# A change to a kernel

A Trainium2 kernel in raw Bass. Each change is traced through the code before it is run; then its result is given, and at the end why.

## The inputs

The reference program's inputs, by name, type and shape:

~~~text
L0_attn_x: float32 [8, 512, 128]
L0_attn_W_write: float32 [128, 128]
L0_attn_W_gate: float32 [1, 128]
L0_attn_W_out: float32 [128, 128]
L0_attn_W_beta: float32 [1, 128]
L0_attn_W_alpha: float32 [1, 128]
L0_attn_dt_bias: float32 [1]
L0_attn_A_log: float32 [1]
L0_ffn_Wqkv: float32 [6, 128, 3072]
L0_ffn_q_scale: float32 [6, 64]
L0_ffn_k_scale: float32 [6, 64]
L0_ffn_Wo: float32 [6, 1024, 128]
L0_ffn_ln_g: float32 [6, 128]
L0_ffn_ln_b: float32 [6, 128]
L0_ffn_W1: float32 [6, 128, 682]
L0_ffn_b1: float32 [6, 682]
L0_ffn_W2: float32 [6, 341, 128]
L0_ffn_b2: float32 [6, 128]
L1_attn_wq: float32 [128, 1, 128]
L1_attn_wk: float32 [128, 1, 128]
L1_attn_wv: float32 [128, 1, 128]
L1_attn_wo: float32 [1, 128, 128]
L1_ffn_Wg: float32 [128, 8]
L1_ffn_bg: float32 [8]
L1_ffn_W1: float32 [8, 128, 512]
L1_ffn_b1: float32 [8, 512]
L1_ffn_W2: float32 [8, 512, 128]
L1_ffn_b2: float32 [8, 128]
L2_attn_Wqk: float32 [128, 128]
L2_attn_bqk: float32 [128]
L2_attn_Wv: float32 [128, 128]
L2_attn_bv: float32 [128]
L2_attn_gamma: float32 [2, 128]
L2_attn_beta: float32 [2, 128]
L2_attn_rel_emb: float32 [32, 1]
L2_ffn_router_w: float32 [128, 8]
L2_ffn_router_b: float32 [8]
L2_ffn_W1: float32 [8, 128, 512]
L2_ffn_b1: float32 [8, 512]
L2_ffn_W2: float32 [8, 512, 128]
L2_ffn_b2: float32 [8, 128]
L3_attn_Wq: float32 [128, 128]
L3_attn_bq: float32 [128]
L3_attn_Wk: float32 [128, 128]
L3_attn_bk: float32 [128]
L3_attn_Wv: float32 [128, 128]
L3_attn_bv: float32 [128]
L3_attn_Wo: float32 [128, 128]
L3_attn_bo: float32 [128]
L3_ffn_Wg: float32 [8, 128]
L3_ffn_W1: float32 [8, 128, 512]
L3_ffn_b1: float32 [8, 512]
L3_ffn_W2: float32 [8, 512, 128]
L3_ffn_b2: float32 [8, 128]
~~~

## The kernel

This version passes the check below. Parts that the changes do not touch are left out, as marked.

~~~python
import math
import numpy as np
import concourse.bass as bass
from concourse import mybir
from contextlib import ExitStack
F32 = mybir.dt.float32
F32R = mybir.dt.float32r
BF16 = mybir.dt.bfloat16
I32 = mybir.dt.int32
ALU = mybir.AluOpType
ACT = mybir.ActivationFunctionType
AX = mybir.AxisListType.X
P = 128
SEQS = 8
TOKENS = 512
# ... lines 16 to 18 left out
class Phase:
# ... lines 20 to 22 left out
    def sb(self, name, shape, dtype=F32):
        return self.ctx.enter_context(self.nc.sbuf_tensor(f"{self.name}_{name}", shape, dtype))
    def ps(self, name, shape, dtype=F32):
        return self.ctx.enter_context(self.nc.psum_tensor(f"{self.name}_{name}", shape, dtype))
    def sem(self, name):
        s = self.nc.alloc_semaphore(f"{self.name}_{name}")
        self.sems.append(s)
        return s
def run_phase(nc, name, body):
    with ExitStack() as ctx:
        ph = Phase(nc, name, ctx)
# ... lines 34 to 36 left out
class Normaliser:
    def __init__(self, nc, ph, g, banks, x_hat=None):
        self.nc, self.g, self.turned = nc, g, banks
# ... lines 40 to 44 left out
        self.wait_taken, self.stats_ready, self.aggregated, self.var_ready, self.rstd_ready, self.x_hat_ready, self.turned_ready, self.xh_ready = (
            ph.sem(f"ln_{n}") for n in ("wait_taken", "stats_ready", "aggregated", "var_ready", "rstd_ready", "x_hat_ready", "turned_ready", "xh_ready"))
# ... lines 47 to 49 left out
    def finished(self, eng):
        eng.wait_ge(self.xh_ready, SEQS + 2)
    def vector(self, dve):
        nc, g, at = self.nc, self.g, self.at
        with dve.Fori(1, SEQS // 2 + 1) as pair:
            def tile(i, t):
                return g.X[:, bass.ds(pair * 2 + (i - 2), 1), t * P:(t + 1) * P]
# ... lines 57 to 68 left out
            for i in range(2):
                dve.wait_ge(self.rstd_ready, at(pair, i))
                dve.wait_ge(self.turned_ready, at(pair, i))
                dve.sem_inc(self.wait_taken, 1)
                for t in range(TILES):
                    last = nc.vector.tensor_scalar(self.x_hat[:, i, t * P:(t + 1) * P].unsqueeze(1), tile(i, t),
                                                   self.mean_var[:, i, t, 0:1], self.rstd[:, i, t:t + 1], ALU.subtract, ALU.mult)
                last.then_inc(self.x_hat_ready, 1)
        self.finished(dve)
    def gpsimd(self, pool):
        nc, g, at = self.nc, self.g, self.at
        with pool.Fori(1, SEQS // 2 + 1) as pair:
            for i in range(2):
                pool.wait_ge(self.var_ready, at(pair, i))
                nc.gpsimd.tensor_tensor(self.rstd[:, i], self.var_eps[:, i], g.minus_half[:, 0:TILES], ALU.pow).then_inc(self.rstd_ready, 1)
        self.finished(pool)
    def tensor(self, pe):
        nc, g, at = self.nc, self.g, self.at
        pe.sem_inc(self.turned_ready, 2)
        with pe.Fori(1, SEQS // 2 + 1) as pair:
            for i in range(2):
                pe.wait_ge(self.x_hat_ready, at(pair, i))
                pe.wait_ge(self.xh_ready, at(pair, i))
                for t in range(TILES):
                    last = nc.tensor.transpose(self.turned[i][:, t * P:(t + 1) * P], self.x_hat[:, i, t * P:(t + 1) * P], g.ident[:])
                last.then_inc(self.turned_ready, 1)
        self.finished(pe)
    def scalar(self, act):
        nc, g, at = self.nc, self.g, self.at
        act.sem_inc(self.xh_ready, 2)
        with act.Fori(1, SEQS // 2 + 1) as pair:
            for i in range(2):
                act.wait_ge(self.turned_ready, at(pair, i) + 2)
                act.sem_inc(self.wait_taken, 1)
                nc.scalar.copy(g.XH[:, bass.ds(pair * 2 + (i - 2), 1), :], self.turned[i][:].unsqueeze(1)).then_inc(self.xh_ready, 1)
        self.finished(act)
def moe_phase(nc, g, name, w, gelu, top2):
    E, FC = 8, 4
    TOKEN_TILES = SEQS * TILES
# ... lines 108 to 119 stand in the diff
        wg = ph.sb("wg", [P, E])
        wg_rows = ph.sb("wg_rows", [E, P])
        bg = ph.sb("bg", [P, E])
        not_less = ph.sb("not_less", [P, P])
        ones = ph.sb("ones", [P, P])
        count = ph.sb("count", [P, P])
        row_id = ph.sb("row_id", [P, 1 + 2 * TOKEN_TILES])
        spare = ph.sb("spare", [P, g.SPARE])
        stats = ph.sb("stats", [P, TOKEN_TILES, 6])
# ... lines 129 to 133 left out
        score = ph.sb("score", [P, TOKEN_TILES, E])
        tmp = ph.sb("tmp", [P, TOKEN_TILES, E])
        tmp2 = ph.sb("tmp2", [P, TOKEN_TILES, E])
        small = ph.sb("small", [P, 8, TOKEN_TILES])
        pick = ph.sb("pick", [P, E, NT])
        keep = ph.sb("keep", [P, E, NT])
        upto = ph.sb("upto", [P, E, NT])
        place = ph.sb("place", [P, E, NT])
        per = ph.sb("per", [P, 4, E])
        per_i = ph.sb("per_i", [P, E], I32)
        pos_i = ph.sb("pos_i", [P, 3, NT], I32)
        pos = ph.sb("pos", [P, 3, NT])
        at_row = ph.sb("at_row", [P, NT, P], BF16)
        at_col = ph.sb("at_col", [P, NT, NJ], BF16)
        row_of = ph.sb("row_of", [P, NT, 2, NJ], BF16)
        part_listed = ph.sb("part_listed", [P, NJ])
        whole_listed = ph.sb("whole_listed", [P, NJ])
        listed = ph.sb("listed", [P, NJ])
        take = ph.sb("take", [P, NJ], I32)
        put = ph.sb("put", [P, NJ], I32)
# ... lines 154 to 178 stand in the diff
            return g.y_rows[1 + tile * P:1 + (tile + n) * P, :].rearrange("(t p) d -> p t d", p=P)
        def token(t):
            return g.X[:, t // TILES, (t % TILES) * P:(t % TILES + 1) * P]
        SPAN = NT // CHUNKS
        TABLES = {ACT.Gelu: "gelu_and_others", ACT.Gelu_apprx_tanh: "gelu_apprx_tanh_and_others"}
        def of(s):
            return slice(s * TILES, (s + 1) * TILES)
        def fetch_back(eng, k):
            for i in range(BUFS):
                eng.wait_ge(sent[i], 16 * len(range(i, NJ, BUFS)))
            for s in range(SEQS):
                eng.dma_start(back[k][:, of(s), :], y_rows(k * TOKEN_TILES + s * TILES, TILES)).then_inc(returned[k][s], 16)
        with nc.Block() as block:
            @block.sync
            def _(sp):
# ... lines 194 to 204 left out
                sp.dma_start(w1[:].rearrange("p e b f -> p e (b f)"), w["w1"].rearrange("e d f -> d e f")).then_inc(q["w1_loaded"], 16)
                for s in range(SEQS):
                    sp.wait_ge(q["rows_ready"], s + 1)
                    sp.dma_start(x_rows(s * TILES, TILES), rows[:, of(s), :]).then_inc(q["rows_stored"], 16)
# ... lines 209 to 212 left out
            def _(act):
                for s in range(SEQS):
                    act.wait_ge(q["shift_ready"], s + 1)
                    for t in range(s * TILES, (s + 1) * TILES):
                        last = nc.scalar.activation(rows[:, t, :], token(t), ACT.Identity, bias=shift[:, t:t + 1], scale=rstd[:, t:t + 1])
                    last.then_inc(q["rows_ready"], 1)
                if top2:
                    act.wait_ge(q["step"], 3)
                    nc.scalar.activation(score[:], tmp[:], ACT.Exp).then_inc(q["exp_ready"], 1)
                nc.scalar.preload_act_table_set(TABLES[gelu])
                act.wait_ge(q["small_loaded"], SMALL_LOADS)
                for c in range(CHUNKS):
# ... lines 225 to 253 stand in the diff
                    for b in range(FC):
                        last = nc.scalar.activation(hid[:, j % 2, b, :], bank[:, 2 + j % 4, b * P:(b + 1) * P], gelu, bias=b1[:, bass.ds(e * FC + b, 1)])
                    last.then_inc(q["gelu_done"], 1)
                if top2:
                    fetch_back(act, 1)
                    for s in range(SEQS):
                        act.wait_ge(returned[1][s], 16)
                        for t in range(s * TILES, (s + 1) * TILES):
                            at = back[1][:, t, :]
                            last = nc.scalar.activation(at, at, ACT.Identity, scale=small[:, 7, t:t + 1])
                        last.then_inc(q["weighed"], 1)
            @block.tensor
            def _(pe):
                def turn_rows(s):
                    pe.wait_ge(q["rows_ready"], s + 1)
                    if s >= 2:
                        pe.wait_ge(q["xh_ready"], s - 1)
                    for t in range(TILES):
                        last = nc.tensor.transpose(bank[:, s % 2, t * P:(t + 1) * P], rows[:, s * TILES + t, :], g.ident[:])
                    last.then_inc(q["turned"], 1)
                turn_rows(0)
                pe.wait_ge(q["small_loaded"], SMALL_LOADS)
                if wg_by_expert:
                    nc.tensor.transpose(bank[:, LISTS, 0:E], wg_rows[:], g.ident[0:E, 0:E]).then_inc(q["router_turned"], 1)
                def logits(s):
                    if wg_by_expert and s == 0:
                        pe.wait_ge(q["router_ready"], 1)
                    pe.wait_ge(q["xh_ready"], s + 1)
                    for t in range(s * TILES, (s + 1) * TILES):
                        last = nc.tensor.matmul(bank[:, LOGITS, t * E:(t + 1) * E], g.XH[:, s, (t % TILES) * P:(t % TILES + 1) * P], wg[:], start=True, stop=True)
# ... lines 284 to 289 left out
                pe.wait_ge(q["pick_ready"], 1)
                picked = pick[:].rearrange("p e t -> p (e t)")
                nc.tensor.matmul(bank[:, TOTALS, 0:NT * E], ones[:], picked, start=True, stop=True).then_inc(q["ranked"], 1)
                nc.tensor.matmul(bank[:, RANKS, 0:NT * E], not_less[:], picked, start=True, stop=True).then_inc(q["ranked"], 1)
                for t in range(NT):
                    if t % (NT // CHUNKS) == 0:
                        pe.wait_ge(q["lists_ready"], t // (NT // CHUNKS) + 1)
                        pe.wait_ge(q["row_of_ready"], t // (NT // CHUNKS) + 1)
                        pe.wait_ge(q["parts_ready"], t // (NT // CHUNKS) + 1)
# ... lines 299 to 323 stand in the diff
                    for b in range(FC):
# ... lines 325 to 337 stand in the diff
                    pool.wait_ge(q["var_ready"], s + 1)
                    nc.gpsimd.tensor_tensor(rstd[:, of(s)], var_eps[:, of(s)], g.minus_half[:, 0:TILES], ALU.pow).then_inc(q["rstd_ready"], 1)
                pool.wait_ge(q["small_loaded"], SMALL_LOADS)
                for c in range(CHUNKS):
                    part = slice(c * SPAN, (c + 1) * SPAN)
                    pool.wait_ge(q["cols_ready"], c + 1)
                    nc.gpsimd.tensor_tensor(row_of[:, part, 0, :], at_col[:, part, :], row_id[:, 1 + c * SPAN:1 + (c + 1) * SPAN].unsqueeze(2).to_broadcast([P, SPAN, NJ]), ALU.mult).then_inc(q["row_of_ready"], 1)
# ... lines 345 to 354 stand in the diff
                                                 made[:, j % BUFS, :], None).then_inc(sent[j % BUFS], 16)
                for j in range(AHEAD):
                    fetch(j)
                pool.wait_ge(q["put_ready"], 1)
                for j in range(NJ):
                    if j + AHEAD < NJ:
                        fetch(j + AHEAD)
                    send(j)
            @block.vector
            def _(dve):
# ... lines 365 to 375 left out
                def row_shift(s):
                    dve.wait_ge(q["rstd_ready"], s + 1)
                    nc.vector.scalar_tensor_tensor(shift[:, of(s)], mean_var[:, of(s), 0], -1.0, rstd[:, of(s)], ALU.mult, ALU.mult).then_inc(q["shift_ready"], 1)
                def copy_rows(s):
                    dve.wait_ge(q["turned"], s + 1)
                    nc.vector.tensor_copy(g.XH[:, s, :], bank[:, s % 2, :]).then_inc(q["xh_ready"], 1)
                row_stats(0)
                row_variance(0)
                for s in range(1, SEQS):
# ... lines 385 to 387 left out
                    if s == 4:
# ... lines 389 to 391 left out
                        if wg_by_expert:
                            dve.wait_ge(q["router_turned"], 1)
                            nc.vector.tensor_copy(wg[:], bank[:, LISTS, 0:E]).then_inc(q["router_ready"], 1)
# ... lines 395 to 405 left out
                def spread(row):
                    return small[:, row, :].unsqueeze(2).to_broadcast([P, TOKEN_TILES, E])
                def first_of(src, row, onehot):
                    done(nc.vector.tensor_tensor(tmp[:], src, spread(row), ALU.is_equal))
                    done(nc.vector.tensor_tensor(tmp[:], tmp[:], g.rank8[:].unsqueeze(1).to_broadcast([P, TOKEN_TILES, E]), ALU.mult))
# ... lines 411 to 442 left out
                done(nc.vector.tensor_tensor_scan(upto[:].rearrange("p e t -> p (e t)"), keep[:].rearrange("p e t -> p (e t)"),
                                                  bank[:, TOTALS, 0:NT * E], 0.0, ALU.mult, ALU.add))
# ... lines 445 to 447 left out
                done(nc.vector.tensor_tensor_scan(per[:, 1, :], ones[:, 0:E], per[:, 0, :], 0.0, ALU.mult, ALU.add))
                done(nc.vector.tensor_tensor(per[:, 2, :], per[:, 1, :], per[:, 0, :], ALU.subtract))
                done(nc.vector.tensor_scalar(per[:, 3, :], per[:, 2, :], float(P), None, ALU.mult))
                dve.wait_ge(q["ranked"], 2)
                done(nc.vector.tensor_tensor(place[:], bank[:, RANKS, 0:NT * E].rearrange("p (e t) -> p e t", e=E), upto[:], ALU.add))
                done(nc.vector.tensor_tensor(place[:], place[:], per[:, 3, :].unsqueeze(2).to_broadcast([P, E, NT]), ALU.add))
# ... lines 454 to 459 left out
                for c in range(CHUNKS):
                    part = slice(c * SPAN, (c + 1) * SPAN)
                    nc.vector.tensor_tensor(at_col[:, part, :], count[:, 0:NJ].unsqueeze(1).to_broadcast([P, SPAN, NJ]),
                                            pos[:, 1, part].unsqueeze(2).to_broadcast([P, SPAN, NJ]), ALU.is_equal).then_inc(q["cols_ready"], 1)
                    nc.vector.tensor_tensor(at_row[:, part, :], count[:].unsqueeze(1).to_broadcast([P, SPAN, P]),
                                            pos[:, 2, part].unsqueeze(2).to_broadcast([P, SPAN, P]), ALU.is_equal).then_inc(q["lists_ready"], 1)
                done(nc.vector.tensor_tensor(past[:], count[:, 0:NJ].unsqueeze(2).to_broadcast([P, NJ, E]),
                                             per[:, 1, :].unsqueeze(1).to_broadcast([P, NJ, E]), ALU.is_ge))
                done(nc.vector.tensor_reduce(owner_f[:, 0, :], past[:], AX, ALU.add))
                done(nc.vector.tensor_scalar(owner_f[:, 1, :], owner_f[:, 0, :], float(E - 1), None, ALU.min))
                done(nc.vector.tensor_copy(owner[:], owner_f[:, 1, :]))
                dve.sem_inc(q["owner_ready"], 1)
                dve.wait_ge(q["listed_done"], 1)
                done(nc.vector.tensor_copy(part_listed[:], bank[:, LISTS, 0:NJ]))
                done(nc.vector.tensor_tensor(whole_listed[:], bank[:, LISTS, NJ:2 * NJ], part_listed[:], ALU.add))
                lists = whole_listed[:]
                if top2:
                    done(nc.vector.tensor_scalar(listed[:], lists, float(TOKEN_TILES * P), -float(TOKEN_TILES * P), ALU.is_gt, ALU.mult))
                    done(nc.vector.tensor_tensor(take[:], listed[:], lists, ALU.add))
                else:
                    done(nc.vector.tensor_copy(take[:], lists))
                dve.sem_inc(q["take_ready"], 1)
# ... lines 482 to 513 stand in the diff
                        for t in range(s * TILES, (s + 1) * TILES):
                            last = nc.vector.scalar_tensor_tensor(token(t), back[0][:, t, :], small[:, 6, t:t + 1], token(t), ALU.mult, ALU.add)
                        done(last)
                        dve.wait_ge(q["weighed"], s + 1)
                    done(nc.vector.tensor_tensor(g.X[:, s, :], g.X[:, s, :], back[CHOICES - 1][:, of(s), :].rearrange("p t d -> p (t d)"), ALU.add))
    run_phase(nc, name, body)
def softmax_attention_phase(nc, g, name, w, causal_only):
    rope = causal_only
    Q_BANK, ROT_BANK, K_BANK, SCORE, TURNED, OUT = 0, 1, 2, (3, 4), 5, (6, 7)
    def body(ph):
# ... lines 524 to 555 left out
        bank = ph.ps("bank", [P, 8, TOKENS])
        names = ["loaded", "rot_ready", "stats_ready", "aggregated", "var_ready", "rstd_ready", "shift_ready", "x_hat_ready", "x_turned", "xs_ready",
                 "q_projected", "k_projected", "k_rot_projected", "v_projected", "q_scaled", "q_rotated", "q_ready",
                 "k_scaled", "k_rotated", "k_ready", "v_ready", "vo_done", "vo_ready", "scores_done", "masked_ready",
                 "max_ready", "probs_ready", "turned", "probs_t_ready", "out_done", "inv_ready", "y_ready", "x_added"]
        q = {n: ph.sem(n) for n in names}
# ... lines 562 to 572 left out
        with nc.Block() as block:
# ... lines 574 to 585 left out
            def _(act):
# ... lines 587 to 592 left out
                def copy_probs_t(s, t):
                    n = keys(t) * P
                    act.wait_ge(q["turned"], nth(s, t))
                    after(act, "out_done", nth(s, t) - 2)
                    nc.scalar.copy(probs_t[:, t % 2, 0:n], bank[:, TURNED, 0:n]).then_inc(q["probs_t_ready"], 1)
# ... lines 598 to 605 left out
                def value(s):
                    act.wait_ge(q["v_projected"], s + 1)
                    after(act, "vo_done", s)
                    if rope:
                        nc.scalar.copy(v_t[:], bank[:, ROT_BANK, :]).then_inc(q["v_ready"], 1)
                    else:
                        nc.scalar.activation(v_t[:], bank[:, ROT_BANK, :], ACT.Relu, bias=bias[:, 2:3]).then_inc(q["v_ready"], 1)
                def value_out(s):
                    act.wait_ge(q["vo_done"], s + 1)
                    after(act, "out_done", nth(s - 2, TILES - 1))
                    nc.scalar.copy(vo[:, s % 2].rearrange("p t d -> p (t d)"), bank[:, K_BANK, :]).then_inc(q["vo_ready"], 1)
                def normalise(s):
                    act.wait_ge(q["shift_ready"], s + 1)
# ... lines 619 to 622 left out
                def copy_rows(s):
                    act.wait_ge(q["x_turned"], s + 1)
                    after(act, "v_projected", s - 1)
                    nc.scalar.copy(xs[:, s % 2], bank[:, Q_BANK, :]).then_inc(q["xs_ready"], 1)
# ... lines 627 to 655 left out
            def _(pe):
# ... lines 657 to 664 left out
                def turn(s, t):
# ... lines 666 to 669 left out
                    last.then_inc(q["turned"], 1)
# ... lines 671 to 704 left out
                def turn_rows(s):
# ... lines 706 to 709 left out
                    last.then_inc(q["x_turned"], 1)
# ... lines 711 to 746 left out
            def _(pool):
# ... lines 748 to 751 left out
                for s in range(-2, SEQS):
                    if is_seq(s + 2):
                        pool.wait_ge(q["var_ready"], s + 3)
                        after(pool, "x_hat_ready", s + 2)
                        nc.gpsimd.tensor_tensor(rstd[:], var_eps[:], g.minus_half[:, 0:TILES], ALU.pow).then_inc(q["rstd_ready"], 1)
# ... lines 757 to 760 left out
            def _(dve):
# ... lines 762 to 770 left out
                def add_output(s, t):
                    xt = g.X[:, s, t * P:(t + 1) * P]
# ... lines 773 to 776 left out
                    if rope:
                        nc.vector.scalar_tensor_tensor(xt, out, inv_sum[:, t:t + 1], xt, ALU.mult, ALU.add).then_inc(q["x_added"], 1)
                    else:
                        nc.vector.scalar_tensor_tensor(y[:], out, inv_sum[:, t:t + 1], bo[:], ALU.mult, ALU.add).then_inc(q["y_ready"], 1)
                        dve.wait_ge(q["y_ready"], nth(s, t))
                        nc.vector.scalar_tensor_tensor(xt, y[:], 0.0, xt, ALU.max, ALU.add).then_inc(q["x_added"], 1)
# ... lines 783 to 794 left out
                def row_shift(s):
                    dve.wait_ge(q["rstd_ready"], s + 1)
                    after(dve, "x_hat_ready", s)
                    nc.vector.scalar_tensor_tensor(shift[:], mean_var[:, :, 0], -1.0, rstd[:], ALU.mult, ALU.mult).then_inc(q["shift_ready"], 1)
                def rope_products(s, side, dst, i):
# ... lines 800 to 802 left out
                    scaled, turned = ((Q_BANK, ROT_BANK), (K_BANK, Q_BANK))[i]
# ... lines 804 to 806 left out
                    nc.vector.tensor_tensor(rotated[:, i], bank[0:64, turned, :], sin[:], ALU.mult).then_inc(q[side + "_rotated"], 1)
# ... lines 808 to 837 left out
def chunk_attention_phase(nc, g, name, w):
    PAIRS = SEQS // 2
    SPAN = 2 * P - 1
    def body(ph):
# ... lines 842 to 874 left out
        q = {n: ph.sem(n) for n in names}
        LOADS = 16 * 9
        norm = Normaliser(nc, ph, g, s_ps)
        with nc.Block() as block:
# ... lines 879 to 892 left out
            def _(act):
# ... lines 894 to 897 left out
                with act.Fori(1, PAIRS + 1) as pair:
                    def at(i):
                        return (pair - 1) * 2 + (i + 1)
                    for i in range(2):
                        nc.scalar.copy(xs[:, i], g.XH[:, bass.ds(pair * 2 + (i - 2), 1), :].rearrange("p a t -> p (a t)")).then_inc(q["xs_ready"], 1)
# ... lines 903 to 911 left out
                    for i in range(2):
                        act.wait_ge(q["turned"], at(i))
                        nc.scalar.copy(probs_t[:, i], a_ps[i][:]).then_inc(q["probs_t_ready"], 1)
            @block.tensor
            def _(pe):
# ... lines 917 to 922 left out
                with pe.Fori(1, PAIRS + 1) as pair:
# ... lines 924 to 937 left out
                    for i in range(2):
# ... lines 939 to 941 left out
                        last.then_inc(q["turned"], 1)
# ... lines 943 to 954 left out
            def _(dve):
# ... lines 956 to 962 left out
                with dve.Fori(1, PAIRS + 1) as pair:
# ... lines 964 to 976 left out
                    for i in range(2):
# ... lines 978 to 983 left out
                        nc.vector.tensor_tensor(tiles(masked, i), tiles(masked, i), spread(top, i), ALU.subtract).then_inc(q["centred"], 1)
# ... lines 985 to 989 left out
                    for i in range(2):
                        dve.wait_ge(q["inv_ready"], at(i))
                        dve.wait_ge(q["out_done"], at(i) + 2)
                        for t in range(TILES):
                            xt = g.X[:, bass.ds(pair * 2 + (i - 2), 1), t * P:(t + 1) * P].rearrange("p a t -> p (a t)")
# ... lines 995 to 997 left out
def local_transformer_phase(nc, g, name, w):
    LAYERS, HEADS, HD, BLOCK, WIN, BACK = 6, 16, 64, 32, 64, 32
    INNER = HEADS * HD
    CH = INNER // P
    HIDDEN = 341
# ... lines 1003 to 1009 left out
    WEIGHED, WO_BANK = ((0, 1), (4, 5)), 2
    FFN_TURN, FFN_BACK, FFN_HIDDEN, FFN_OUT = (6, 7), 6, (6, 7, 3), {1: 3, 2: 7}
    def body(ph):
        sb = ph.sb
# ... lines 1014 to 1017 left out
        w1 = sb("w1", [P, 2 * HIDDEN])
# ... lines 1019 to 1056 left out
        bank = ph.ps("bank", [P, 8, TOKENS])
# ... lines 1058 to 1066 left out
        q = {k: ph.sem(k) for k in (*per_tile, *per_seq)}
        consts_loaded, wqkv_loaded, wo_loaded, ffn_loaded = (ph.sem(k) for k in ("consts_loaded", "wqkv_loaded", "wo_loaded", "ffn_loaded"))
        vals_loaded = [ph.sem(f"vals_loaded{i}") for i in range(2)]
        split_hi, split_lo = ph.sem("split_hi"), ph.sem("split_lo")
        masks_ready, tables_ready, pads_ready = ph.sem("masks_ready"), ph.sem("tables_ready"), ph.sem("pads_ready")
# ... lines 1072 to 1106 left out
        with nc.Block() as block:
            @block.sync
            def _(sp):
# ... lines 1110 to 1114 left out
                def load_wqkv(layer):
                    sp.wait_ge(split_lo, 3 * layer)
# ... lines 1117 to 1120 left out
                def load_ffn(layer):
                    sp.wait_ge(q["seq_done"], seq("seq_done", layer * SEQS - 1))
                    sp.dma_start(w1[:], w["W1"][layer]).then_inc(ffn_loaded, 16)
# ... lines 1124 to 1162 left out
            def _(pe):
# ... lines 1164 to 1198 left out
                def project_v(m, k):
                    if m % TILES == 0:
                        pe.wait_ge(q["ys_ready"], seq("ys_ready", m // TILES))
                    if m % PER_LAYER == 0:
                        pe.wait_ge(split_lo, 3 * (m // PER_LAYER) + 3)
# ... lines 1204 to 1210 left out
                def project_qk(m, a, k):
                    if m % TILES == 0 and a == 0:
                        pe.wait_ge(q["ys_ready"], seq("ys_ready", m // TILES))
                    if m % PER_LAYER == 0:
                        pe.wait_ge(split_lo, 3 * (m // PER_LAYER) + 1 + a)
# ... lines 1216 to 1298 left out
                def ffn_gate(n, k, chunks):
# ... lines 1300 to 1305 left out
                    for i in chunks:
                        h0, hn = HCH[i]
                        nc.tensor.matmul(bank[0:hn, FFN_HIDDEN[i], :], w1[:, HIDDEN + h0:HIDDEN + h0 + hn], xn[:], start=True, stop=True).then_inc(q["gate_done"], 1)
                def ffn_a(n, k, chunks):
                    if 0 in chunks:
                        after_qk(k)
                    for i in chunks:
                        h0, hn = HCH[i]
                        pe.wait_ge(q["gelu_done"], seq("gelu_done", n, i + 1))
                        nc.tensor.matmul(bank[0:hn, FFN_HIDDEN[i], :], w1[:, h0:h0 + hn], xn[:], start=True, stop=True).then_inc(q["a_done"], 1)
# ... lines 1316 to 1366 left out
            def _(act):
                norm.scalar(act)
                credit(act, ACT_MADE)
                def split_weights(layer, part):
# ... lines 1371 to 1376 left out
                    nc.scalar.copy(wqkv_hi[:, cols], stage[:, cols]).then_inc(split_hi, 1)
                def read_sequence(n):
# ... lines 1379 to 1383 left out
                    nc.scalar.copy(ys_hi[HD:P, n % 2, :], g.XHP[HD:P, s, 0:TOKENS]).then_inc(q["ys_hi_ready"], 1)
# ... lines 1385 to 1387 left out
                def copy_v(m):
# ... lines 1389 to 1392 left out
                    nc.scalar.copy(v_tile[:, :, :, 0:HD], two(VALUES).rearrange("p (c a d) -> p a c d", a=2, d=HD)).then_inc(q["v_copied"], 1)
# ... lines 1394 to 1397 left out
                def copy_probs(m):
                    act.wait_ge(q["probs_turned"], tile("probs_turned", m))
                    act.wait_ge(q["pv_done"], tile("pv_done", m - 1))
                    nc.scalar.copy(probs_t[:].rearrange("p c t -> p (c t)"), two(PROBS)).then_inc(q["probs_t_ready"], 1)
                def copy_qk(m, a):
# ... lines 1403 to 1406 left out
                    nc.scalar.copy(dst, two(QK_TURN[a]).rearrange("p (c t) -> p c t", t=P)).then_inc(q["qkt_copied"], 1)
# ... lines 1408 to 1413 left out
                def copy_out(m):
                    act.wait_ge(q["out_turned"], tile("out_turned", m))
                    act.wait_ge(q["wo_done"], tile("wo_done", m - 1))
                    nc.scalar.copy(att_t[:].rearrange("p c t -> p (c t)"), two(OUT_TURN)).then_inc(q["out_copied"], 1)
# ... lines 1418 to 1424 left out
                def ffn_normalise(n):
                    act.wait_ge(q["shift_ready"], seq("shift_ready", n))
# ... lines 1427 to 1436 left out
                def gelus(n):
                    nc.scalar.activation(table_pick[:, 1:2], table_pick[:, 0:1], ACT.Gelu)
                    act.wait_ge(q["w2_done"], seq("w2_done", n - 1))
                    for i, (h0, hn) in enumerate(HCH):
                        act.wait_ge(q["gate_done"], seq("gate_done", n, i + 1))
                        nc.scalar.activation(gates[0:hn, i, :], bank[0:hn, FFN_HIDDEN[i], :], ACT.Gelu, bias=b1[0:hn, 3 + i:4 + i]).then_inc(q["gelu_done"], 1)
# ... lines 1443 to 1483 left out
            def _(pool):
# ... lines 1485 to 1489 left out
                def read_sequence(n):
# ... lines 1491 to 1493 left out
                    nc.gpsimd.tensor_tensor(ys_lo[HD:P, n % 2, :], g.XHP[HD:P, s, 0:TOKENS], ys_hi[HD:P, n % 2, :].bitcast(F32),
                                            ALU.subtract).then_inc(q["ys_ready"], 1)
# ... lines 1496 to 1511 left out
                def invert_deviation(n):
                    pool.wait_ge(q["var_ready"], seq("var_ready", n))
                    nc.gpsimd.tensor_tensor(rstd[:], var_eps[:], g.minus_half[:, 0:TILES], ALU.pow).then_inc(q["rstd_ready"], 1)
# ... lines 1515 to 1532 left out
            def _(dve):
# ... lines 1534 to 1547 left out
                def split_weights(layer, part):
                    cols = slice(part * INNER, (part + 1) * INNER)
                    dve.wait_ge(split_hi, 3 * layer + part + 1)
                    nc.vector.tensor_tensor(wqkv_lo[:, cols], stage[:, cols], wqkv_hi[:, cols].bitcast(F32), ALU.subtract).then_inc(split_lo, 1)
                def centre(m):
# ... lines 1553 to 1557 left out
                    nc.vector.tensor_tensor(scores[:].rearrange("p c a k -> p a c k"), src, top[:].unsqueeze(3).to_broadcast([P, 2, CH, WIN]),
                                            ALU.subtract).then_inc(q["centred"], 1)
# ... lines 1560 to 1572 left out
                def divide(m, i):
                    weighed = bank[:, WEIGHED[i][0]:WEIGHED[i][1] + 1, 0:4 * (HD + 1)].rearrange("p a (c d) -> p a c d", d=HD + 1)
                    dve.wait_ge(q["pv_done"], tile("pv_done", m, i + 1))
                    nc.vector.reciprocal(inv_sum[:, i].unsqueeze(3), weighed[:, :, :, HD:HD + 1]).then_inc(q["sums_inverted"], 1)
# ... lines 1577 to 1597 left out
                def ffn_shift(n):
                    dve.wait_ge(q["rstd_ready"], seq("rstd_ready", n))
                    nc.vector.scalar_tensor_tensor(shift[:], mean_var[:, :, 0], -1.0, rstd[:], ALU.mult, ALU.mult).then_inc(q["shift_ready"], 1)
                def ffn_products(n):
                    for i, (h0, hn) in enumerate(HCH):
                        dve.wait_ge(q["gelu_done"], seq("gelu_done", n, i + 1))
# ... lines 1604 to 1645 left out
def add_back_phase(nc, g, name):
    def body(ph):
        xs = ph.sb("xs", [P, 2, TOKENS])
        turned = [ph.ps(f"turned{i}", [P, TOKENS]) for i in range(2)]
        xs_ready, done, added = ph.sem("xs_ready"), ph.sem("turned_ready"), ph.sem("added")
        PAIRS = SEQS // 2
        with nc.Block() as block:
            @block.scalar
            def _(act):
                with act.Fori(1, PAIRS + 1) as pair:
                    for i in range(2):
                        act.wait_ge(done, (pair - 1) * 2 + (i + 1))
                        nc.scalar.copy(xs[:, i], g.XH[:, bass.ds(pair * 2 + (i - 2), 1), :].rearrange("p a t -> p (a t)")).then_inc(xs_ready, 1)
# ... lines 1659 to 1669 left out
            def _(dve):
                dve.sem_inc(added, 2)
                with dve.Fori(1, PAIRS + 1) as pair:
                    for i in range(2):
                        dve.wait_ge(done, pair * 2 + (i + 1))
                        xt = g.X[:, bass.ds(pair * 2 + (i - 2), 1), :].rearrange("p a t -> p (a t)")
                        nc.vector.tensor_tensor(xt, xt, turned[i][:], ALU.add).then_inc(added, 1)
    run_phase(nc, name, body)
def delta_rule_phase(nc, g, name, w):
    PAIRS, LEVELS = SEQS // 2, 7
    def body(ph):
# ... lines 1681 to 1703 left out
        bank = [[ph.ps(f"bank{i}{k}", [P, TOKENS]) for k in range(4)] for i in range(2)]
# ... lines 1705 to 1715 left out
        q = {k: [ph.sem(f"{k}{i}") for i in range(2)] for k in ("t1_done", "t1_ready", "u_done", "ut_done", "inv_ready", "inv_t_ready", "off_ready",
                                                                 "vs_done", "update_done", "v_new_ready", "state_ready")}
        q.update({k: ph.sem(k) for k in count if k not in q})
        loaded, weights_turned, weights_ready, rate_ready, pads_ready, wait_taken = (
            ph.sem(k) for k in ("loaded", "weights_turned", "weights_ready", "rate_ready", "pads_ready", "wait_taken"))
# ... lines 1721 to 1747 left out
        with nc.Block() as block:
# ... lines 1749 to 1757 left out
            def _(pe):
# ... lines 1759 to 1762 left out
                nc.tensor.transpose(bank[0][0][:, P:2 * P], wout[:], g.ident[:]).then_inc(weights_turned, 1)
                pe.wait_ge(weights_ready, 1)
                pe.wait_ge(pads_ready, 1)
                with pe.Fori(1, PAIRS + 1) as pair:
# ... lines 1767 to 1785 left out
                    for i in range(2):
# ... lines 1787 to 1789 left out
                        wait(pe, pair, "xt_ready", i)
# ... lines 1791 to 1853 left out
            def _(act):
# ... lines 1855 to 1860 left out
                nc.scalar.copy(wout_t[:], bank[0][0][:, P:2 * P]).then_inc(weights_ready, 1)
                with act.Fori(1, PAIRS + 1) as pair:
                    def copy(i, k, dst, key, done_key):
                        wait(act, pair, done_key, i)
                        done(nc.scalar.copy(dst, bank[i][k][:]), key, i)
# ... lines 1866 to 1930 left out
            def _(dve):
# ... lines 1932 to 1936 left out
                with dve.Fori(1, PAIRS + 1) as pair:
                    for i in range(2):
                        wait(dve, pair, "xt_ready", i)
# ... lines 1940 to 2009 left out
                    for i in range(2):
# ... lines 2011 to 2014 left out
                        wait(dve, pair, "y_ready", i)
                        xt = seq_of(g.X, pair, i)
                        done(nc.vector.tensor_tensor(xt, xt, big["y"][:, i], ALU.add), "x_added", i)
    run_phase(nc, name, body)
class Kept:
    def __init__(self, nc, ctx):
        def sb(name, shape):
            return ctx.enter_context(nc.sbuf_tensor(name, shape, F32))
# ... lines 2023 to 2025 left out
        self.ident = sb("ident", [P, P])
# ... lines 2027 to 2029 left out
        self.x_rows = nc.dram_tensor("x_rows", (1 + SEQS * TOKENS, P), F32).ap()
        self.y_rows = nc.dram_tensor("y_rows", (1 + 2 * SEQS * TOKENS + self.SPARE * P, P), F32).ap()
def load_phase(nc, g, x, a):
    def body(ph):
        loaded = ph.sem("loaded")
        zeroed = ph.sem("zeroed")
        with nc.Block() as block:
            @block.sync
            def _(sp):
                sp.dma_start(g.X[:].rearrange("p s (t d) -> p (s t) d", d=P), x.rearrange("s (t p) d -> p (s t) d", p=P)).then_inc(loaded, 16)
                sp.dma_start(g.ident[:], a["ident"]).then_inc(loaded, 16)
                sp.dma_start(g.rank8[:], a["rank8"]).then_inc(loaded, 16)
                sp.wait_ge(zeroed, 1)
                sp.dma_start(g.x_rows[0:1, :].rearrange("a p -> p a"), g.XHP[:, 0, 0:1], allow_slow_non_contiguous=True).then_inc(loaded, 16)
# ... lines 2044 to 2087 left out
    c = {"ident": np.eye(P, dtype=f), "rank8": np.tile(np.arange(8, 0, -1, dtype=f), (P, 1))}
# ... lines 2089 to 2136 left out
~~~

## The check

Each version is built for the chip and then run in the instruction-level simulator with its race detector on. The run must end, and the outputs must be finite and agree with the reference within bounds. A version can fail by a data race, a semaphore race, a deadlock, NaN or inf, wrong values, a read of memory that it has not written, or a refusal by the build. The simulator fills memory that was never written with NaN and refuses most reads of bytes that still belong to an earlier tile. The race detector takes semaphore waits and drains, with what follows from them, as order. Queue order serves between TensorE's matmuls and transposes, except in the row-tile case below; on another engine it does not order a compute instruction's write after an earlier compute instruction's read, whatever the distance. It also counts as data races, when nothing orders them, two engines on one PSUM bank and 32-partition quadrant, reads included; two matmuls from different row tiles of one tiling mode into one bank and quadrant; and two Pool instructions in which different Q7 cores both read or both write the same 16 partitions, the cores being counted from each operand's start partition. A wait on an engine's compute instruction covers its earlier compute instructions. Most reads of SBUF or PSUM bytes last written under another tensor's name are refused, padding included.

## Change 1, to the kernel above

~~~diff
--- before.py
+++ after.py
@@ -108,12 +108,11 @@
     CHOICES = 2 if top2 else 1
     NT = TOKEN_TILES * CHOICES
     NJ = (NT * P + E * (P - 1)) // P
-    CHUNKS, AHEAD, BUFS = 4, 6, 8
+    CHUNKS, AHEAD, BUFS, TAKEN = 4, 10, 8, 12
     LOGITS, LISTS = 6, 7
     RANKS, TOTALS = 2, 3
     def body(ph):
         w1 = ph.sb("w1", [P, E, FC, P])
-        wt_hi, wt_lo = (ph.sb(n, [P, 2, FC, P], F32R) for n in ("wt_hi", "wt_lo"))
         w2 = ph.sb("w2", [P, E, FC, P])
         b1 = ph.sb("b1", [P, E * FC])
         b2 = ph.sb("b2", [P, E, P])
@@ -154,25 +153,25 @@
         past = ph.sb("past", [P, NJ, E])
         owner_f = ph.sb("owner_f", [P, 2, NJ])
         owner = ph.sb("owner", [P, NJ], I32)
-        taken = ph.sb("taken", [P, BUFS, P])
+        taken = ph.sb("taken", [P, TAKEN, P])
         made = ph.sb("made", [P, BUFS, P])
-        xt_hi, xt_lo = (ph.sb(n, [P, 2, P], F32R) for n in ("xt_hi", "xt_lo"))
+        xt = ph.sb("xt", [P, 2, P])
         hid = ph.sb("hid", [P, 2, FC, P])
         back = [v[:].rearrange("p e b f -> p (e b) f") for v in (w1, w2)]
         bank = ph.ps("bank", [P, 8, 512])
         names = ["small_loaded", "w1_loaded", "w2_loaded", "b1_loaded", "router_turned", "router_ready", "stats_ready", "aggregated", "var_ready",
-                 "rstd_ready", "shift_ready", "rows_ready", "rows_stored", "turned", "xh_ready", "wt_hi_ready", "wt_lo_ready",
+                 "rstd_ready", "shift_ready", "rows_ready", "rows_stored", "turned", "xh_ready",
                  "logits_ready", "step", "exp_ready", "pick_ready", "ranked", "cols_ready", "row_of_ready", "parts_ready", "lists_ready", "listed_done", "owner_ready", "take_ready", "put_ready",
-                 "x_turned", "hi_ready", "lo_ready", "hid_done", "gelu_done", "y_done", "y_ready", "weighed"]
+                 "x_turned", "xt_ready", "hid_done", "gelu_done", "y_done", "y_ready", "weighed"]
         q = {n: ph.sem(n) for n in names}
-        fetched = [ph.sem(f"fetched{i}") for i in range(BUFS)]
+        fetched = [ph.sem(f"fetched{i}") for i in range(TAKEN)]
         sent = [ph.sem(f"sent{i}") for i in range(BUFS)]
         returned = [[ph.sem(f"returned{k}_{s}") for s in range(SEQS)] for k in range(CHOICES)]
         has_gbias = w["bg"] is not None
         wg_by_expert = w["wg_t"] is not None
         SMALL_LOADS = 16 * (6 + (1 if has_gbias else 0))
         def fetched_all(slot_of):
-            return fetched[slot_of % BUFS], 16 * (slot_of // BUFS + 1)
+            return fetched[slot_of % TAKEN], 16 * (slot_of // TAKEN + 1)
         def x_rows(tile, n):
             return g.x_rows[1 + tile * P:1 + (tile + n) * P, :].rearrange("(t p) d -> p t d", p=P)
         def y_rows(tile, n):
@@ -225,29 +224,12 @@
                     part = slice(c * SPAN, (c + 1) * SPAN)
                     act.wait_ge(q["cols_ready"], c + 1)
                     nc.scalar.activation(row_of[:, part, 1, :], at_col[:, part, :], ACT.Identity, scale=row_id[:, 0:1]).then_inc(q["parts_ready"], 1)
-                def split_hi(j):
-                    act.wait_ge(q["x_turned"], j + 1)
-                    if j >= 2:
-                        act.wait_ge(q["hid_done"], j - 1)
-                    nc.scalar.copy(xt_hi[:, j % 2, :], bank[:, j % 2, 0:P]).then_inc(q["hi_ready"], 1)
                 def expert(j):
                     return act.value_load(owner[0:1, j:j + 1], min_val=0, max_val=E - 1)
-                def weights_hi(j, e):
-                    if j >= 2:
-                        act.wait_ge(q["hid_done"], j - 1)
-                    nc.scalar.copy(wt_hi[:, j % 2, :, :], w1[:, bass.ds(e, 1), :, :].rearrange("p a b f -> p (a b) f")).then_inc(q["wt_hi_ready"], 1)
                 act.wait_ge(q["owner_ready"], 1)
-                act.wait_ge(q["w1_loaded"], 16)
                 act.wait_ge(q["b1_loaded"], 16)
-                e_next = expert(0)
-                weights_hi(0, e_next)
-                split_hi(0)
                 for j in range(NJ):
-                    e = e_next
-                    if j + 1 < NJ:
-                        split_hi(j + 1)
-                        e_next = expert(j + 1)
-                        weights_hi(j + 1, e_next)
+                    e = expert(j)
                     if j >= 2:
                         act.wait_ge(q["y_done"], j - 1)
                     act.wait_ge(q["hid_done"], j + 1)
@@ -299,25 +281,23 @@
                     last = nc.tensor.matmul(bank[:, LISTS, 0:2 * NJ], at_row[:, t, :], row_of[:, t, :, :].rearrange("p a c -> p (a c)"), start=(t == 0), stop=(t == NT - 1))
                 last.then_inc(q["listed_done"], 1)
                 pe.wait_ge(q["take_ready"], 1)
+                pe.wait_ge(q["w1_loaded"], 16)
                 pe.wait_ge(q["w2_loaded"], 16)
                 def turn(j):
                     pe.wait_ge(*fetched_all(j))
                     if j >= 2:
-                        pe.wait_ge(q["lo_ready"], j - 1)
-                    nc.tensor.transpose(bank[:, j % 2, 0:P], taken[:, j % BUFS, :], g.ident[:]).then_inc(q["x_turned"], 1)
-                def up(j):
-                    pe.wait_ge(q["lo_ready"], j + 1)
-                    pe.wait_ge(q["wt_lo_ready"], j + 1)
+                        pe.wait_ge(q["xt_ready"], j - 1)
+                    nc.tensor.transpose(bank[:, j % 2, 0:P], taken[:, j % TAKEN, :], g.ident[:]).then_inc(q["x_turned"], 1)
+                def expert(j):
+                    return pe.value_load(owner[0:1, j:j + 1], min_val=0, max_val=E - 1)
+                def up(j, e):
+                    pe.wait_ge(q["xt_ready"], j + 1)
                     if j >= 4:
                         pe.wait_ge(q["gelu_done"], j - 3)
                     for b in range(FC):
-                        out = bank[:, 2 + j % 4, b * P:(b + 1) * P]
-                        nc.tensor.matmul(out, wt_hi[:, j % 2, b, :], xt_hi[:, j % 2, :], start=True, stop=False)
-                        nc.tensor.matmul(out, wt_lo[:, j % 2, b, :], xt_hi[:, j % 2, :], start=False, stop=False)
-                        last = nc.tensor.matmul(out, wt_hi[:, j % 2, b, :], xt_lo[:, j % 2, :], start=False, stop=True)
+                        last = nc.tensor.matmul(bank[:, 2 + j % 4, b * P:(b + 1) * P], w1[:, bass.ds(e, 1), b, :], xt[:, j % 2, :], start=True, stop=True)
                     last.then_inc(q["hid_done"], 1)
-                def down(j):
-                    e = pe.value_load(owner[0:1, j:j + 1], min_val=0, max_val=E - 1)
+                def down(j, e):
                     pe.wait_ge(q["gelu_done"], j + 1)
                     if j >= 2:
                         pe.wait_ge(q["y_ready"], j - 1)
@@ -325,13 +305,16 @@
                         last = nc.tensor.matmul(bank[:, 6 + j % 2, 0:P], hid[:, j % 2, b, :], w2[:, bass.ds(e, 1), b, :], start=(b == 0), stop=(b == FC - 1))
                     last.then_inc(q["y_done"], 1)
                 turn(0)
+                e_last = None
                 for j in range(NJ):
                     if j + 1 < NJ:
                         turn(j + 1)
-                    up(j)
+                    e = expert(j)
+                    up(j, e)
                     if j:
-                        down(j - 1)
-                down(NJ - 1)
+                        down(j - 1, e_last)
+                    e_last = e
+                down(NJ - 1, e_last)
             @block.gpsimd
             def _(pool):
                 for s in range(SEQS):
@@ -345,10 +328,10 @@
                 pool.wait_ge(q["rows_stored"], 16 * SEQS)
                 pool.wait_ge(q["take_ready"], 1)
                 def fetch(j):
-                    if j >= BUFS:
-                        pool.wait_ge(q["x_turned"], j - BUFS + 1)
-                    nc.gpsimd.indirect_dma_start(taken[:, j % BUFS, :], None, g.x_rows,
-                                                 bass.IndirectOffsetOnAxis(ap=take[:, j:j + 1], axis=0)).then_inc(fetched[j % BUFS], 16)
+                    if j >= TAKEN:
+                        pool.wait_ge(q["x_turned"], j - TAKEN + 1)
+                    nc.gpsimd.indirect_dma_start(taken[:, j % TAKEN, :], None, g.x_rows,
+                                                 bass.IndirectOffsetOnAxis(ap=take[:, j:j + 1], axis=0)).then_inc(fetched[j % TAKEN], 16)
                 def send(j):
                     pool.wait_ge(q["y_ready"], j + 1)
                     nc.gpsimd.indirect_dma_start(g.y_rows, bass.IndirectOffsetOnAxis(ap=put[:, j:j + 1], axis=0),
@@ -482,32 +465,25 @@
                 done(nc.vector.scalar_tensor_tensor(listed[:], lists, 0.0, spare[:, 0:NJ], ALU.is_equal, ALU.mult))
                 done(nc.vector.tensor_tensor(put[:], listed[:], lists, ALU.add))
                 dve.sem_inc(q["put_ready"], 1)
-                def split_lo(j):
-                    dve.wait_ge(q["hi_ready"], j + 1)
-                    nc.vector.tensor_tensor(xt_lo[:, j % 2, :], bank[:, j % 2, 0:P], xt_hi[:, j % 2, :].bitcast(F32), ALU.subtract).then_inc(q["lo_ready"], 1)
+                def copy_taken(j):
+                    dve.wait_ge(q["x_turned"], j + 1)
+                    if j >= 2:
+                        dve.wait_ge(q["hid_done"], j - 1)
+                    nc.vector.tensor_copy(xt[:, j % 2, :], bank[:, j % 2, 0:P]).then_inc(q["xt_ready"], 1)
                 def expert(j):
                     return dve.value_load(owner[0:1, j:j + 1], min_val=0, max_val=E - 1)
-                def weights_lo(j, e):
-                    dve.wait_ge(q["wt_hi_ready"], j + 1)
-                    nc.vector.tensor_tensor(wt_lo[:, j % 2, :, :], w1[:, bass.ds(e, 1), :, :].rearrange("p a b f -> p (a b) f"),
-                                            wt_hi[:, j % 2, :, :].bitcast(F32), ALU.subtract).then_inc(q["wt_lo_ready"], 1)
                 def finish(j, e):
                     if j >= BUFS:
                         dve.wait_ge(sent[j % BUFS], 16 * (j // BUFS))
                     dve.wait_ge(q["y_done"], j + 1)
                     nc.vector.tensor_tensor(made[:, j % BUFS, :], bank[:, 6 + j % 2, 0:P], b2[:, bass.ds(e, 1), :].rearrange("p a d -> p (a d)"), ALU.add).then_inc(q["y_ready"], 1)
-                dve.wait_ge(q["w1_loaded"], 16)
-                experts = [expert(0)]
-                weights_lo(0, experts[0])
-                split_lo(0)
+                copy_taken(0)
                 for j in range(NJ):
                     if j + 1 < NJ:
-                        split_lo(j + 1)
-                        experts.append(expert(j + 1))
-                        weights_lo(j + 1, experts[j + 1])
+                        copy_taken(j + 1)
                     if j:
-                        finish(j - 1, experts[j - 1])
-                finish(NJ - 1, experts[NJ - 1])
+                        finish(j - 1, expert(j - 1))
+                finish(NJ - 1, expert(NJ - 1))
                 for s in range(SEQS):
                     dve.wait_ge(returned[0][s], 16)
                     if top2:
~~~

### Trace

1. Hunks in order.
 - Constants: `AHEAD` 6 to 10, new `TAKEN = 12`, `BUFS` stays 8; `wt_hi`, `wt_lo` go.
 - Buffers: `taken` gets 12 slots; `xt_hi`, `xt_lo` become one F32 `xt` of 2 slots; semaphores `wt_hi_ready`, `wt_lo_ready`, `hi_ready`, `lo_ready` go and `xt_ready` comes; `fetched` has 12 entries; `fetched_all` uses `TAKEN`.
 - ScalarE: `split_hi`, `weights_hi` and the `w1_loaded` wait go; `expert(j)` loads once per trip.
 - TensorE: new `w1_loaded` wait; `turn` waits on `xt_ready`; `up(j, e)` reads `w1` through a register; `down` gets its expert as an argument.
 - Pool: `fetch` is indexed by `TAKEN`.
 - VectorE: `copy_taken` replaces `split_lo`, `weights_lo`; the `w1_loaded` wait goes; `finish` gets `expert(j - 1)`.

2. Sizes. For top2, NT = 64 and NJ = (8192 + 1016)//128 = 71; otherwise NT = 32 and NJ = 39. Per partition, `wt_hi` and `wt_lo` free 2·4096 bytes, the xt pair shrinks from 2048 to 1024, and `taken` grows by 4·512 = 2048. The total falls. Semaphores: minus four, plus one, plus four is one more. The phase then has 35 names, 12 + 8 + 16 slots, 71 in all, below the 256 of a core.

3. Does any wait still name a removed semaphore? The uses of `hi_ready`, `lo_ready`, `wt_hi_ready` and `wt_lo_ready` are all in removed lines. Each `copy_taken` gives `xt_ready` one increment, and the readers are `turn` and `up`. Left-out lines of this body might hold others; none is visible.

4. `taken` slots. `fetch(0)` to `fetch(9)` fill slots 0 to 9 with no wait. Loop trip 0 issues `fetch(10)`, trip 1 `fetch(11)`, trip 2 `fetch(12)` into slot 0 after `x_turned >= 1`, so transpose 0 has read it. Trip 30: `fetch(40)`, slot 4, waits for 29, and transpose 28 is the previous user. Last for NJ = 71: `fetch(70)`, slot 10, waits for 59, and transpose 58 used slot 10. Reads match: `turn(70)` waits on `fetched[10]` for 16·6 = 96, reached by fetches 10, 22, 34, 46, 58, 70.

5. Can two fetches in flight share a `fetched` semaphore? `fetch(12)` follows transpose 0, which followed TensorE's wait for 16 on `fetched[0]`. The increments of one slot are therefore separated by their waits, and none of those waits can be met by mixed DMAs.

6. The PSUM banks 0 and 1. `turn(j)` writes bank j % 2, with `pe.wait_ge(q["xt_ready"], j - 1)` from j = 2. `turn(2)` needs 1, so copy 0 has read bank 0; `turn(70)` needs 69, copy 68 on bank 0. `copy_taken(j)` waits on `x_turned` j + 1. While VectorE reads bank j % 2, TensorE may only be in the other bank or in 2 to 7. The first use follows `take_ready`, which VectorE raises after its copies of the row transposes. No collision is left here.

7. Slots of `xt`. `copy_taken(2)` writes slot 0 after `hid_done >= 1`, so `up(0)` has read it. At j = 70 it needs 69, and `up(68)` is the reader of slot 0. `up(j)` waits for `xt_ready` j + 1. Both directions are held by semaphores, with none taken from queue order.

8. Hidden banks 2 + j % 4. `up(4)` reuses bank 2 after `gelu_done >= 1`. RANKS and TOTALS, banks 2 and 3, are read by VectorE before `take_ready`. Within a bank, four matmuls with `start=True, stop=True` write disjoint 128-column ranges. Per the Trainium skill's PSUM page, `first_mm` clears bits and not data; nothing accumulates later, so the earlier columns stand.

9. Who orders `w1`? Its load increments `w1_loaded` by 16, and TensorE, now the only reader before it is reused, waits for 16. Later `back[0]` overwrites `w1`: `fetch_back` waits for every `sent[i]` at its full count. Send j follows `y_ready`, which follows `y_done` of `down(j)`, behind `up(j)` on TensorE; all 71 sends cover all `up` reads. ScalarE and VectorE no longer read `w1` as weights, so losing their waits opens nothing.

10. `owner` reads. ScalarE waits on `owner_ready`. TensorE waits on `take_ready`, incremented by VectorE after `done(nc.vector.tensor_copy(owner[:], ...))`. VectorE reads its own result past `done`, whose definition is in left-out lines; the old `expert(0)` stood past it too. TensorE keeps `e_last` while loading another value: trip 1 loads expert 1, then `down(0, e_last)` uses expert 0. Does a second load disturb the first value? The old ScalarE loop held `e` while loading `e_next`, and VectorE held a list of them, so each load yields a value that survives the next. The order of indices is right: `down(70, e_last)` gets expert 70.

11. Deadlock walk. TensorE: turn 0, turn 1, up 0, turn 2, up 1, down 0, turn 3, up 2, down 1. VectorE: copy 0, copy 1, copy 2, finish 0, copy 3, finish 1. Copy 2 needs turn 2 and `hid_done` 1 from up 0; turn 2 needs copy 0; up 1 needs copy 1; down 0 needs gelu 0, which needs `hid_done` 1. Finish 0 needs down 0, and TensorE reaches that without copy 3. Middle trip j = 30: copy 31 needs turn 31 and up 29; turn 31 needs copy 29; up 30 needs copy 30; down 29 needs gelu 29; finish 29 follows. At the end, down 70 needs gelu 70 and `y_ready` 69, from finish 68.

12. Pool in that cycle. Trip 0 asks `fetch(10)`, then `send(0)`, which needs finish 0. Turn 11 needs trip 1, which needs send 0 only. Finish 8 needs `sent[0] >= 16`, that is send 0. Trip 60 waits for `x_turned` 59, already behind. Nothing closes into a loop.

13. ScalarE: gelu j writes `hid` slot j % 2 after `y_done` j − 1, so `down(j - 2)` has read it. It reads bank 2 + j % 4 after `hid_done` j + 1. Its bias read keeps the `b1_loaded` wait. Unchanged otherwise.

14. New operands. The stationary `w1[:, bass.ds(e, 1), b, :]` is F32 of [128, 1, 128], the moving `xt[:, j % 2, :]` F32 [128, 128], output [128, 128] F32 within one bank. Dtypes agree, the partition dimension is dim 0, and contraction is 128. `down` gives an F32 matmul a register-held moving operand of just this shape, so a register address works on TensorE in one role. Is it accepted as the stationary one? No printed line does that. In `add_back_phase`, ScalarE copies `g.XH` at a register offset into a static `xs`, which might hint at a limit on TensorE, or only at convenience. The Trainium skill does not state such a limit. This stays open as a build risk.

15. Values. The old sum was hi·hi + lo·hi + hi·lo of the same product; the new one is an F32 matmul w1ᵀ·xt, whose accuracy is not lower. `tensor_copy` from F32 PSUM to F32 SBUF is plain and reads one PSUM input. `finish(j - 1, expert(j - 1))` selects the same bias row as before.

16. Weighing. Every new edge closes: `taken` by `x_turned`, `xt` by `hid_done`, banks 0 and 1 by `xt_ready`, `w1` by `w1_loaded` and by the `sent` waits. The riskiest new access is the register-addressed stationary read of `w1`; its data order is closed by `pe.wait_ge(q["w1_loaded"], 16)`, while its acceptance by the build rests on likeness to the `w2` operand. A pass is the forecast, with a build refusal as the main alternative.

Verdict before the run: it passes the check (chance of passing: 75 in 100).

### Result

The version was refused by the build.

~~~text
AssertionError: a register-held lhsT / LDWEIGHTS address is not supported with float32 operands
  line 34, in run_phase: body(ph)
  line 247, in body: @block.tensor
  line 313, in _: up(j, e)
  line 298, in up: last = nc.tensor.matmul(bank[:, 2 + j % 4, b * P:(b + 1) * P], w1[:, bass.ds(e, 1), b, :], xt[:, j % 2, :], start=True, stop=True)
~~~

## Trying a fix

Step 14 left this open: line 298 passes `w1[:, bass.ds(e, 1), b, :]` as float32 lhsT, whose address is register-held, and the build refuses that. The repair must give `up` a static float32 stationary slot; ScalarE can fill `wt` from `w1` with an ordinary copy, ordered by `wt_ready` and `hid_done`.

~~~diff
--- before.py
+++ after.py
@@ -157,4 +157,5 @@
         made = ph.sb("made", [P, BUFS, P])
         xt = ph.sb("xt", [P, 2, P])
+        wt = ph.sb("wt", [P, 2, FC, P])
         hid = ph.sb("hid", [P, 2, FC, P])
         back = [v[:].rearrange("p e b f -> p (e b) f") for v in (w1, w2)]
@@ -163,5 +164,5 @@
                  "rstd_ready", "shift_ready", "rows_ready", "rows_stored", "turned", "xh_ready",
                  "logits_ready", "step", "exp_ready", "pick_ready", "ranked", "cols_ready", "row_of_ready", "parts_ready", "lists_ready", "listed_done", "owner_ready", "take_ready", "put_ready",
-                 "x_turned", "xt_ready", "hid_done", "gelu_done", "y_done", "y_ready", "weighed"]
+                 "x_turned", "xt_ready", "wt_ready", "hid_done", "gelu_done", "y_done", "y_ready", "weighed"]
         q = {n: ph.sem(n) for n in names}
         fetched = [ph.sem(f"fetched{i}") for i in range(TAKEN)]
@@ -227,8 +228,18 @@
                 def expert(j):
                     return act.value_load(owner[0:1, j:j + 1], min_val=0, max_val=E - 1)
+                def weights(j, e):
+                    if j >= 2:
+                        act.wait_ge(q["hid_done"], j - 1)
+                    nc.scalar.copy(wt[:, j % 2, :, :], w1[:, bass.ds(e, 1), :, :].rearrange("p a b f -> p (a b) f")).then_inc(q["wt_ready"], 1)
                 act.wait_ge(q["owner_ready"], 1)
+                act.wait_ge(q["w1_loaded"], 16)
                 act.wait_ge(q["b1_loaded"], 16)
+                e_next = expert(0)
+                weights(0, e_next)
                 for j in range(NJ):
-                    e = expert(j)
+                    e = e_next
+                    if j + 1 < NJ:
+                        e_next = expert(j + 1)
+                        weights(j + 1, e_next)
                     if j >= 2:
                         act.wait_ge(q["y_done"], j - 1)
@@ -291,10 +302,11 @@
                 def expert(j):
                     return pe.value_load(owner[0:1, j:j + 1], min_val=0, max_val=E - 1)
-                def up(j, e):
+                def up(j):
                     pe.wait_ge(q["xt_ready"], j + 1)
+                    pe.wait_ge(q["wt_ready"], j + 1)
                     if j >= 4:
                         pe.wait_ge(q["gelu_done"], j - 3)
                     for b in range(FC):
-                        last = nc.tensor.matmul(bank[:, 2 + j % 4, b * P:(b + 1) * P], w1[:, bass.ds(e, 1), b, :], xt[:, j % 2, :], start=True, stop=True)
+                        last = nc.tensor.matmul(bank[:, 2 + j % 4, b * P:(b + 1) * P], wt[:, j % 2, b, :], xt[:, j % 2, :], start=True, stop=True)
                     last.then_inc(q["hid_done"], 1)
                 def down(j, e):
@@ -311,5 +323,5 @@
                         turn(j + 1)
                     e = expert(j)
-                    up(j, e)
+                    up(j)
                     if j:
                         down(j - 1, e_last)
~~~

The stationary address is now fixed, and the register stays in a ScalarE copy and the moving `w2`. `up(j)` waits for `wt_ready` j + 1; the copy into slot j % 2 waits for `hid_done` j - 1, so `up(j - 2)` has read it. `wt` takes 4096 of the 7168 bytes per partition that change 1 freed. One semaphore is added. The deeper `fetch` run was never simulated, so its outstanding DMAs are the remaining risk; a pass is likely. Chance of passing: 87 in 100.

The patched version passed the check.

The pass confirms that the static `wt` operand is accepted and that the 12-slot `taken` pipeline runs clean in the check; the patched version was not run on a chip. The patch cures the fault for the check. It gives up one part of change 1, the direct read of `w1`, and keeps the rest. TensorE's `w1_loaded` wait stays, though ScalarE's wait and `wt_ready` now cover it.

## Why change 1 failed

The deciding rule comes from the message and turns on role and dtype together: a float32 stationary operand needs an address fixed at build time. Before the change ScalarE and VectorE read `w1` through a register to fill `wt_hi` and `wt_lo`, and TensorE took `wt_hi[:, j % 2, b, :]`, indexed by a Python number. Its register-held `w2[:, bass.ds(e, 1), b, :]` was the moving operand, which the build accepts.

On a chip. The build refuses this version, so no program exists and nothing reaches a chip.

The trace in hindsight. Step 14 reached the right operand. It saw that no printed line has a register-held stationary operand and left the question as a "build risk". Step 16 then forecast a pass on "likeness to the `w2` operand", which assumed one rule for both matmul operands. They play different roles: the TensorE page of the Trainium skill has LDWEIGHTS load the stationary operand separately, while `w2` streams as the moving one.

The printed code gave a weak hint. Before the change the chosen expert's weights went into static two-slot buffers before `up`, while `down` indexed `w2` directly. Those buffers also held the two parts of the hi/lo split, so they had a purpose apart from any limit on the address. Step 14 cited a similar copy in `add_back_phase`, but weighed it as perhaps mere convenience. The limit itself stands in no line of the kernel, so the code alone could raise the doubt and not settle it.

Steps 4, 6 and 7 hold on recount, and the pass of the patched version bears them out: the fetch slots, banks 0 and 1 and the slots of `xt` were left as change 1 made them.

To carry over. When a change hands a matmul an operand whose address is held in a register, check which role it takes: with float32 operands the build refuses a register-held stationary address, while in this kernel it accepts the register-held moving operand `w2`.
